# A change to a kernel

A Trainium2 kernel in raw Bass. Each change is traced through the code before it is run; then its result is given, and at the end why.

## The inputs

From the reference program:

~~~python
kernel_name = 'mk_xattn_seq_d4_seqx_r4_3291c4'
~~~

The reference program's inputs, by name, type and shape:

~~~text
x: float32 [16, 128, 256]
ctx_768: float32 [16, 128, 192]
mask_BxS2_if1: int32 [16, 128]
L0_xattn_ln1_g: float32 [256]
L0_xattn_ln1_b: float32 [256]
L0_xattn_a1_Wq: float32 [256, 1024]
L0_xattn_a1_Wk: float32 [256, 1024]
L0_xattn_a1_Wv: float32 [256, 1024]
L0_xattn_a1_Wo: float32 [1024, 256]
L0_xattn_a1_bo: float32 [256]
L0_xattn_ln2_g: float32 [256]
L0_xattn_ln2_b: float32 [256]
L0_xattn_a2_Wq: float32 [256, 1024]
L0_xattn_a2_Wk: float32 [192, 1024]
L0_xattn_a2_Wv: float32 [192, 1024]
L0_xattn_a2_Wo: float32 [1024, 256]
L0_xattn_a2_bo: float32 [256]
L0_xattn_ln3_g: float32 [256]
L0_xattn_ln3_b: float32 [256]
L0_xattn_ff_Wp: float32 [256, 2048]
L0_xattn_ff_bp: float32 [2048]
L0_xattn_ff_Wo: float32 [1024, 256]
L0_xattn_ff_bo: float32 [256]
L1_xattn_Wq: float32 [256, 2048]
L1_xattn_Wk: float32 [192, 2048]
L1_xattn_Wv: float32 [192, 2048]
L1_xattn_Wo: float32 [2048, 256]
L1_xattn_gamma: float32 [256]
L1_xattn_beta: float32 [256]
L2_xattn_Wq: float32 [256, 1024]
L2_xattn_Wk: float32 [192, 1024]
L2_xattn_Wv: float32 [192, 1024]
L2_xattn_Wo: float32 [1024, 256]
L2_xattn_bo: float32 [256]
L2_xattn_gamma: float32 [256]
L2_xattn_beta: float32 [256]
L3_xattn_Wq1: float32 [256, 1024]
L3_xattn_Wk1: float32 [256, 1024]
L3_xattn_Wv1: float32 [256, 1024]
L3_xattn_Wo1: float32 [1024, 256]
L3_xattn_bo1: float32 [256]
L3_xattn_Wq2: float32 [256, 1024]
L3_xattn_Wk2: float32 [192, 1024]
L3_xattn_Wv2: float32 [192, 1024]
L3_xattn_Wo2: float32 [1024, 256]
L3_xattn_bo2: float32 [256]
L3_xattn_Wp: float32 [256, 2048]
L3_xattn_bp: float32 [2048]
L3_xattn_W2: float32 [1024, 256]
L3_xattn_b2: float32 [256]
L3_xattn_g1: float32 [256]
L3_xattn_be1: float32 [256]
L3_xattn_g2: float32 [256]
L3_xattn_be2: float32 [256]
L3_xattn_g3: float32 [256]
L3_xattn_be3: float32 [256]
~~~

## The kernel

This version passes the check below. Parts that the changes do not touch are left out, as marked.

~~~python
from contextlib import ExitStack
import concourse.bass as bass
from concourse import mybir
ALU = mybir.AluOpType
ACT = mybir.ActivationFunctionType
F32 = mybir.dt.float32
F32R = mybir.dt.float32r
I32 = mybir.dt.int32
AX_X = mybir.AxisListType.X
P = 128
B = 16
D = 256
# ... lines 13 to 20 left out
GROUPS = B // 2
# ... lines 22 to 26 left out
SELF, CROSS, FF, L1 = "self", "cross", "ff", "l1"
KIND = [SELF, CROSS, FF, L1, CROSS, SELF, CROSS, FF]
LAST = len(KIND) - 1
L1PH = KIND.index(L1)
# ... lines 31 to 50 left out
QUADS = [{SELF: 8, CROSS: 8, FF: 0, L1: 4}[k] for k in KIND]
O_USES = [{SELF: 4, CROSS: 4, FF: 0, L1: 4}[k] for k in KIND]
PREP_USES = {SELF: 2, CROSS: 4, FF: 2, L1: 2}
A_CHUNKS = [{SELF: 6, CROSS: 6, FF: 4, L1: 0}[k] for k in KIND]
B_CHUNKS = [{SELF: 2, CROSS: 2, FF: 2, L1: 0}[k] for k in KIND]
def before(counts, ph):
    return sum(counts[:ph])
def attends(ph):
    return ph <= LAST and KIND[ph] in (SELF, CROSS)
# ... lines 60 to 62 left out
def projected(ph, g, left):
    after = later(ph, g, left, 1)
    return after if attends(ph) and attends(after[0]) else None
def prepared(ph, g, left):
    if attends(ph):
        after = later(ph, g, left, 2)
        return after if attends(after[0]) or left == 1 else None
    if KIND[ph] == L1:
        return (ph, g + 2) if left >= 2 else None if left else (ph + 1, 0)
    after = later(ph, g, left, 1)
    return None if after[0] in (L1PH, LAST + 1) and left == 0 else after
def prep_uses(group):
    return PREP_USES[KIND[group[0]]] if group else 0
def l1_order(left):
    if left == 0:
        return ["M0", "X0", "X1", "M1", "C0", "C1"]
    order = ["T0", "T1", "T2", "M0", "T3", "C0", "T4", "M1", "C1", "T5"]
    return order + ["X0", "X1"] if left >= 2 else order
def tail_order(nxt):
# ... lines 82 to 92 stand in the diff
    return 12 if KIND[ph] == L1 else 0
G_BASE = []
_n = 0
for _p in range(LAST + 1):
    G_BASE.append(_n + opening_uses(_p))
    _n = G_BASE[-1] + (GROUPS - 2) * body_uses(_p, LOOP) + body_uses(_p, 1) + body_uses(_p, 0)
G_BASE.append(_n)
assert all(n % 2 == 0 for n in G_BASE)
def uses_before(ph, g):
    if isinstance(g, int) and g == GROUPS - 1:
        return G_BASE[ph] + (GROUPS - 2) * body_uses(ph, LOOP) + body_uses(ph, 1)
    return G_BASE[ph] + g * body_uses(ph, LOOP)
def halves_before(ph, g):
# ... lines 106 to 113 stand in the diff
    return quads_before(ph, g) + QUADS[ph]
def o_before(ph, g):
    return GROUPS * before(O_USES, ph) + g * O_USES[ph]
def context_preps_before(ph, g):
# ... lines 118 to 123 stand in the diff
            return ctx.enter_context(nc.sbuf_tensor(name, shape, dt))
        def sem(name):
            return ctx.enter_context(nc.semaphore(name))
        X = sb("X", [P, B, D])
        XB = sb("XB", [P, 2, D])
# ... lines 129 to 133 left out
        hTh, hTl = sb("hTh", [P, 2, GT], F32R), sb("hTl", [P, 2, GT], F32R)
# ... lines 135 to 182 left out
        context_loaded = sem("context_loaded")
        mask_loaded = sem("mask_loaded")
        stored = sem("stored")
        ident_ready = sem("ident_ready")
        cb_zeroed = sem("cb_zeroed")
# ... lines 188 to 193 stand in the diff
        x_turned = sem("x_turned")
        c_turned = sem("c_turned")
        cu_copied = sem("cu_copied")
        turn_step = sem("turn_step")
        s_full = sem("s_full")
# ... lines 199 to 221 left out
        def rows_of(ph):
# ... lines 223 to 227 left out
            if KIND[ph] == L1:
# ... lines 229 to 242 left out
        RAW_DMAS = [{SELF: 4, CROSS: 8, FF: 2, L1: 3}[k] for k in KIND]
        def raw_due(ph):
            return 16 * (before(RAW_DMAS, ph + 1) - RAW_DMAS[0])
        def wa_due(ph, chunks):
            return before(A_CHUNKS, ph) + chunks
        def wb_due(ph, chunks):
            return before(B_CHUNKS, ph) + chunks
        def stacked(ph, c):
            return KIND[ph] == CROSS and c in (3, 5)
        PARAMS = 2
        def gh_due(ph, g, tiles):
            return GROUPS * 8 * sum(k == FF for k in KIND[:ph]) + 8 * g + tiles
# ... lines 255 to 270 left out
        def opens(g):
            return isinstance(g, int) and g == 0
        def opened(count):
            return not (isinstance(count, int) and count == 0)
        def groups(eng, body, ph):
            body(ph, 0, LOOP)
            with eng.Fori(1, GROUPS - 2) as g:
                body(ph, g, LOOP)
            body(ph, GROUPS - 2, 1)
            body(ph, GROUPS - 1, 0)
        @block.sync
        def _(sp):
            def load_weights(ph):
                for to, src in rows_of(ph):
                    sp.dma_start(to, src).then_inc(raw_loaded, 16)
            def load_context(ph, g):
                n = context_preps_before(ph, g)
                src = t["ctx_768"][bass.ds(2 * g, 2), :, :].rearrange("b p n -> p b n")
                if ph == L1PH and not opens(g):
                    sp.wait_ge(cu_copied, g)
                elif ph > 1 or not opens(g):
                    sp.wait_ge(c_turned, 2 * n)
                if ph == L1PH + 1 and opens(g):
                    sp.wait_ge(cu_copied, GROUPS)
                sp.dma_start(cRaw[:, :, 0:DC], src).then_inc(context_loaded, 16)
                sp.dma_start(cRaw[:, :, DC:2 * P], src[:, :, P:DC]).then_inc(context_loaded, 16)
            def body(ph, g, left):
                nxt = prepared(ph, g, left)
                if KIND[ph] == L1 and left:
                    load_context(ph, g + 1)
# ... lines 301 to 308 stand in the diff
            sp.dma_start(X[:, 0:2, :], xs[:, 0:2, :]).then_inc(x_loaded, 16)
            for n, ((to, src), loaded) in enumerate(zip(rows_of(0), first_loaded)):
                sp.dma_start(to, src).then_inc(loaded, 16)
                if n == 1:
                    sp.dma_start(X[:, 2:4, :], xs[:, 2:4, :]).then_inc(x_second_loaded, 16)
            sp.dma_start(X[:, 4:B, :], xs[:, 4:B, :]).then_inc(x_rest_loaded, 16)
            for ph in range(len(KIND)):
                if attends(ph) and ph and not attends(ph - 1):
                    load_context(ph, 1)
                if ph < LAST and ph + 1 != L1PH + 1:
                    if KIND[ph] != L1:
                        sp.wait_ge(wa_split, wa_due(ph, A_CHUNKS[ph]))
# ... lines 321 to 327 stand in the diff
                if ph == L1PH:
                    load_context(ph, 0)
                    sp.wait_ge(pre_turned, H1)
                    load_weights(ph + 1)
                    sp.wait_ge(pre_full, 2 * H1)
                    sp.dma_start(mask_row, t["mask_BxS2_if1"].rearrange("b n -> (b n)").unsqueeze(0)).then_inc(mask_loaded, 16)
                groups(sp, body, ph)
            sp.wait_ge(stored, 16 * GROUPS)
        @block.gpsimd
        def _(pool):
# ... lines 338 to 341 left out
            def low_part(ph, c):
                pool.wait_ge(wa_rounded, wa_due(ph, c + 1))
                to, off = (WAh, WAl) if stacked(ph, c) else (WAl, WAh)
                pool.tensor_tensor(to[:, chunk(c)], raw[:, chunk(c)], off[:, chunk(c)].bitcast(F32),
                                   ALU.subtract).then_inc(wa_split, 1)
# ... lines 347 to 353 left out
                p4 = Pr[:, i % 4, :].rearrange("p (h n) -> p h n", h=4)
                pool.tensor_tensor(p4, p4, rsum[:, i % 4, :].unsqueeze(2).to_broadcast([P, 4, P]),
                                   ALU.mult).then_inc(p_ready, 1)
            def body(ph, g, left):
                if attends(ph):
# ... lines 359 to 366 stand in the diff
                                       bo_rows[:, ph:ph + 1, :].to_broadcast([P, 2, D]), ALU.add).then_inc(xb_ready, 1)
                if KIND[ph] == FF:
                    if opens(g):
                        low_b(ph, 0)
                        low_b(ph, 1)
# ... lines 372 to 375 left out
                for i in range(QUADS[ph]):
                    if i > 1 or not attends(ph):
                        normalise(ph, g, i)
                    if opens(g) and attends(ph) and i in (3, 5):
# ... lines 380 to 385 left out
                if left == 0 and KIND[ph] == L1:
# ... lines 387 to 392 left out
            for ph in range(len(KIND)):
                if ph == 0:
                    for c in (4, 5):
                        pool.wait_ge(wa_split, c)
# ... lines 397 to 399 left out
        def _(act):
# ... lines 401 to 409 left out
            def turn_x_batch(ph, b, use, k):
                ps = psG[k]
                act.wait_ge(g_full, use + 1)
                if KIND[ph] == L1:
# ... lines 414 to 420 left out
            def turn_c_batch(ph, b, use, k):
                ps = psG[k]
                act.wait_ge(g_full, use + 1)
                if KIND[ph] == L1:
# ... lines 425 to 445 left out
            def drain_q(ph, u, use, k=0):
                act.wait_ge(g_full, use + 1)
                act.activation(Q[:, 2 * u:2 * u + 2, :], psG[k][:, :].rearrange("p (f n) -> p f n", f=2),
                               ACT.Copy, scale=Q_SCALE[ph]).then_inc(g_drained[k], 1)
# ... lines 450 to 452 left out
            def drain_k(u, use):
                act.wait_ge(g_full, use + 1)
                act.activation(K[:, 2 * u:2 * u + 2, :], psG[1][:, :].rearrange("p (f n) -> p f n", f=2),
                               ACT.Copy).then_inc(g_drained[1], 1)
            def drain_v(ph, half, use, weighed=0):
                act.wait_ge(g_full, use + 1)
                if opened(weighed):
                    act.wait_ge(pv_done, weighed)
                act.activation(V[:, 1, half * 512:(half + 1) * 512], psG[1][:, :], ACT.Copy,
                               scale=V_SCALE[ph]).then_inc(g_drained[1], 1)
            def project(ph, use):
                for u in range(4):
# ... lines 465 to 467 left out
                    if ph and u != 1:
                        act.wait_ge(g_full, G_BASE[ph] - opening_uses(ph))
                        round_chunk(ph, 3 + (u + 1) // 2)
                    drain_q(ph, u, use + u, u % 2)
                drain_k(1, use + 5)
                drain_k(3, use + 7)
                drain_v(ph, 0, use + 9)
                drain_v(ph, 1, use + 11)
            def attention(ph, g, left):
                ub, proj, nxt = uses_before(ph, g), projected(ph, g, left), prepared(ph, g, left)
                p0 = 12 if proj else 0
                for j in range(UNITS):
# ... lines 480 to 483 left out
                    if proj and j == 0:
                        drain_q(proj[0], 0, ub)
                    if proj and j == 1:
                        drain_k(1, ub + 3)
                    if proj and j == 2:
                        drain_q(proj[0], 3, ub + 6)
                    if proj and j == 3:
                        drain_v(proj[0], 0, ub + 9)
                    if j + 1 < UNITS:
                        exps(ph, g, 2 * j + 3, psS[1])
                    if proj and j == 0:
                        drain_q(proj[0], 1, ub + 2)
                    if proj and j == 1:
                        drain_q(proj[0], 2, ub + 4)
                    if proj and j == 2:
                        drain_k(3, ub + 7)
                    if opens(g) and j < 2:
                        round_b(ph, j)
                    if left == 0 and attends(ph + 1) and j < 2:
                        if j == 0:
                            act.wait_ge(g_full, uses_before(ph, g))
                        round_chunk(ph + 1, 4 + j)
                if left == 1:
                    act.wait_ge(raw_loaded, raw_due(ph + 1))
                    act.wait_ge(g_full, ub + 8)
                    round_chunk(ph + 1, 0)
                    round_chunk(ph + 1, 1)
                round_o(ph, g, 3)
                if proj:
# ... lines 513 to 522 stand in the diff
                        exps(*proj, n, psS[n])
            def mlp(ph, g, left):
                nxt, ub = prepared(ph, g, left), uses_before(ph, g)
                bias = hid_cols[:, list(HIDDEN_BIAS).index(ph), :]
                if opens(g):
                    act.wait_ge(params_loaded, 16 * PARAMS)
# ... lines 529 to 538 left out
                for m in range(1, 8):
                    gate(m)
                    if opens(g) and m in (1, 2):
# ... lines 542 to 546 left out
            def reassociated(ph, g, left):
                nxt, ub, qb = prepared(ph, g, left), uses_before(ph, g), quads_before(ph, g)
# ... lines 549 to 594 left out
            def drain_t(u, use, k):
                act.wait_ge(g_full, use + 1)
                act.activation(TT[:, 2 * u:2 * u + 2, :], psG[k][:, :].rearrange("p (m n) -> p m n", m=2),
                               ACT.Copy, scale=D1 ** -0.5).then_inc(g_drained[k], 1)
# ... lines 599 to 603 left out
            bodies = {SELF: attention, CROSS: attention, FF: mlp, L1: reassociated}
            for c in range(4):
                act.wait_ge(first_loaded[c // 2], 16)
                round_chunk(0, c)
                if c == 1:
                    act.wait_ge(norms_loaded, 16)
# ... lines 610 to 616 stand in the diff
                            act.wait_ge(pre_turned, n + 1)
                            if n >= 2:
                                act.wait_ge(pre_full, n - 1)
                            act.activation(Pr[:, 2 * s, :], psS[s][:, :], ACT.Copy).then_inc(pre_q, 1)
                        if n >= 1:
                            round_product(n - 1)
                    round_product(2 * H1 - 1)
                    turn_x(ph, 0, (G_BASE[ph] - 12, 0))
                    turn_c(ph, (G_BASE[ph] - 10, 0))
                    for u in range(6):
                        drain_t(u, G_BASE[ph] - 8 + u, u % 2)
                    turn_x(ph, 1, (G_BASE[ph] - 2, 0))
                    exps(ph, 0, 0, psS[0])
                if attends(ph) and opening_uses(ph):
                    prep = PREP_USES[KIND[ph]]
                    project(ph, G_BASE[ph] - prep - 12)
                    turn_x(ph, 1, (G_BASE[ph] - prep, 0))
                    if KIND[ph] == CROSS:
                        turn_c(ph, (G_BASE[ph] - 2, 0))
# ... lines 636 to 639 left out
        def _(dve):
            def moments_part(step, done, st, m, y, a, c, e, n):
                if n == 0:
                    dve.wait_ge(step, done)
                    dve.tensor_tensor(a[:, 0, :], st[:, :, 1], st[:, :, 4], ALU.add).then_inc(step, 1)
                    dve.tensor_tensor(a[:, 1, :], st[:, :, 1], st[:, :, 4], ALU.subtract).then_inc(step, 1)
                    dve.tensor_tensor(a[:, 2, :], st[:, :, 2], st[:, :, 5], ALU.add).then_inc(step, 1)
                elif n == 1:
# ... lines 648 to 650 left out
                    dve.tensor_scalar(c[:, 1, :], a[:, 2, :], 1.0 / D, EPS, ALU.mult, ALU.add).then_inc(step, 1)
                elif n == 2:
                    dve.wait_ge(step, done + 6)
                    dve.tensor_tensor(e, c[:, 0, :], c[:, 1, :], ALU.add).then_inc(step, 1)
# ... lines 655 to 657 left out
                elif n == 4:
                    dve.wait_ge(step, done + 8)
                    dve.tensor_scalar(y[:, 0, :].bitcast(I32), a[:, 0, :].bitcast(I32), -1.0, MAGIC, ALU.mult, ALU.add).then_inc(step, 1)
                else:
# ... lines 662 to 667 left out
                    else:
                        dve.scalar_tensor_tensor(y[:, k + 1, :], c[:, 0, :], 1.5, y[:, k, :], ALU.add, ALU.mult).then_inc(step, 1)
            NORM_PARTS = 16
            def norm_part(ph, g, n):
                done = LN_STEPS * norms_before(ph, g)
                if KIND[ph] == L1:
                    if n == 0:
                        for b in range(2):
                            dve.tensor_copy(Z[:, b:b + 1, :], X[:, bass.ds(2 * g + b, 1), :]).then_inc(z_ready, 1)
                elif n == 0:
                    for b in range(2):
                        dve.bn_stats(stats[:, b, :], X[:, bass.ds(2 * g + b, 1), :].rearrange("p b n -> p (b n)")).then_inc(ln_step, 1)
                elif n < NORM_PARTS - 1:
                    moments_part(ln_step, done + 2, stats, means[:, :], rstd, sa, sc, ve[:, :], n - 1)
                else:
                    dve.wait_ge(ln_step, done + LN_STEPS)
                    for b in range(2):
                        dve.tensor_scalar(Z[:, b:b + 1, :], X[:, bass.ds(2 * g + b, 1), :], means[:, b:b + 1], rstd[:, 3, b:b + 1],
                                          ALU.subtract, ALU.mult).then_inc(z_ready, 1)
            def normalise_tokens(ph, g):
                for n in range(NORM_PARTS):
                    norm_part(ph, g, n)
            def turn_x_batch(ph, g, b, use, k):
                r, done = 2 * (GROUPS * ph + g), 4 * norms_before(ph, g)
                ps, cols = psG[k], slice(b * P, (b + 1) * P)
                dve.wait_ge(g_full, use + 1)
                dve.wait_ge(x_turned, r + b + 1)
                if KIND[ph] == L1:
                    dve.tensor_tensor(hTl[:, :, cols], ps[:, 0:GT].rearrange("p (c n) -> p c n", c=2),
                                      hTh[:, :, cols].bitcast(F32), ALU.subtract).then_inc(g_drained[k], 1)
                    return
                for c in range(2):
                    dve.tensor_scalar(hTf[:, c, cols], ps[:, c * P:(c + 1) * P], norm_cols[:, ph, 0, c:c + 1],
                                      norm_cols[:, ph, 1, c:c + 1], ALU.mult, ALU.add).then_inc(turn_step, 1)
                dve.wait_ge(turn_step, done + 2 * b + 2)
                dve.tensor_tensor(hTl[:, :, cols], hTf[:, :, cols], hTh[:, :, cols].bitcast(F32),
                                  ALU.subtract).then_inc(g_drained[k], 1)
            def turn_c_batch(ph, g, b, use, k):
                ps, cols = psG[k], slice(b * P, (b + 1) * P)
                dve.wait_ge(g_full, use + 1)
                dve.wait_ge(c_turned, 2 * context_preps_before(ph, g) + b + 1)
                if KIND[ph] == L1:
                    dve.tensor_copy(cB[0:DB, b, 0, :], ps[0:DB, P:2 * P])
                    dve.tensor_copy(cB[DB:P, b, 1, :], ps[DB:P, P:2 * P]).then_inc(g_drained[k], 1)
                else:
                    dve.tensor_tensor(cTl[:, :, cols], ps[:, 0:GT].rearrange("p (c n) -> p c n", c=2),
                                      cTh[:, :, cols].bitcast(F32), ALU.subtract).then_inc(g_drained[k], 1)
# ... lines 715 to 720 left out
            def copy_context(g):
                if not opens(g):
# ... lines 723 to 726 left out
            def score_maxima(ph, g, i):
                dve.wait_ge(s_full, quads_before(ph, g) + i + 1)
                ps = l1_ps[i % 3] if KIND[ph] == L1 else psS[i % 2]
                maxima(ph, g, i, ps[:, :].rearrange("p (h n) -> p h n", h=4))
            def reciprocals(ph, g, i):
                dve.wait_ge(exp_done, quads_before(ph, g) + i + 1)
                dve.reciprocal(rsum[:, i % 4, :], esum[:, i % 4, :]).then_inc(rsum_ready, 1)
            def drain_turned(ph, g, i):
                dve.wait_ge(t_full, quads_before(ph, g) + i + 1)
                dve.tensor_copy(PT[:, i % 2, :], psT[i % 2][:, :]).then_inc(pt_ready, 1)
            def low_o(ph, g, o):
# ... lines 738 to 751 stand in the diff
                dve.wait_ge(g_full, use + 1)
                dve.tensor_copy(K[:, 2 * u:2 * u + 2, :], psG[k][:, :].rearrange("p (f n) -> p f n", f=2)).then_inc(g_drained[k], 1)
            def drain_v(ph, half, use, weighed=0):
                dve.wait_ge(g_full, use + 1)
                if opened(weighed):
                    dve.wait_ge(pv_done, weighed)
                dve.tensor_scalar(V[:, 0, half * 512:(half + 1) * 512], psG[0][:, :], V_SCALE[ph], None,
                                  ALU.mult).then_inc(g_drained[0], 1)
            def project(ph, use):
                if ph == 0:
                    dve.wait_ge(x_second_loaded, 16)
                for n in range(0, 5):
                    norm_part(ph, 1, n)
                drain_k(0, use + 4, 0)
                if ph:
                    low_chunk(ph, 5)
                for n in range(5, 8):
                    norm_part(ph, 1, n)
                drain_k(2, use + 6, 0)
                for n in range(8, 11):
                    norm_part(ph, 1, n)
                drain_v(ph, 0, use + 8)
                for n in range(11, NORM_PARTS):
                    norm_part(ph, 1, n)
                drain_v(ph, 1, use + 10)
            def attention(ph, g, left):
# ... lines 778 to 789 stand in the diff
                        score_maxima(ph, g, 2 * j + 3)
                    if j:
                        low_o(ph, g, j - 1)
# ... lines 793 to 827 stand in the diff
                bias = hid_cols[:, list(HIDDEN_BIAS).index(ph), :]
                if opens(g):
                    dve.wait_ge(params_loaded, 16 * PARAMS)
                own_writes(ph, g)
                for m in range(8):
# ... lines 833 to 835 left out
                    dve.scalar_tensor_tensor(Uf[:, m % 4, :], hidden_ps[m % 4][:, 0:GT], bias[:, m:m + 1], GE[:, m % 4, :],
                                             ALU.add, ALU.mult).then_inc(hidden_done, 1)
                    if nxt:
                        for n in range(3 * m, min(3 * m + 3, NORM_PARTS)):
                            norm_part(*nxt, n)
# ... lines 841 to 847 stand in the diff
                own_writes(ph, g)
                def low_u(i):
                    j, hi, lo = i % 2, U_hi[i // 2], U_lo[i // 2]
                    cols = slice(j * 512, (j + 1) * 512)
                    dve.wait_ge(u_rounded, 4 * g + i + 1)
# ... lines 853 to 857 left out
                def add_stream(b):
                    use = at(f"M{b}")
                    k = use % 2
                    if not opens(g):
                        dve.wait_ge(post_done, 2 * g)
                    dve.wait_ge(g_full, ub + use + 1)
                    dve.tensor_tensor(R1[:, b:b + 1, :], psG[k][:, 0:D].unsqueeze(1), X[:, bass.ds(2 * g + b, 1), :],
                                      ALU.add).then_inc(g_drained[k], 1)
                    dve.wait_ge(g_drained[k], halves_before(ph, g) + use // 2 + 1)
                    dve.bn_stats(pstats[:, b, :], R1[:, b, :]).then_inc(post_step, 1)
                def norms(start, end):
                    if nxt:
                        for n in range(start, end):
                            norm_part(*nxt, n)
                def last_norm(start, end):
                    if not opens(g):
                        for n in range(start, end):
                            post_part(g - 1, n)
                reciprocals(ph, g, 0)
                score_maxima(ph, g, 1)
                last_norm(0, 3)
                score_maxima(ph, g, 2)
                last_norm(3, 5)
                reciprocals(ph, g, 1)
                score_maxima(ph, g, 3)
                reciprocals(ph, g, 2)
# ... lines 884 to 886 left out
                reciprocals(ph, g, 3)
# ... lines 888 to 893 left out
                norms(0, 6)
                low_u(2)
                norms(6, 16)
# ... lines 897 to 903 left out
                if left:
                    turn_c_batch(ph, g + 1, 1, ub + at("C1"), 0)
                    copy_context(g + 1)
                    score_maxima(ph, g + 1, 0)
# ... lines 908 to 912 left out
            def post_part(g, n):
# ... lines 914 to 920 left out
                for b in range(2):
# ... lines 922 to 927 left out
                    else:
                        dve.wait_ge(post_step, done + 3 + b)
                        dve.tensor_tensor(X[:, bass.ds(2 * g + b, 1), :], R3[:, b:b + 1, :], bo_rows[:, 8:9, :],
                                          ALU.add).then_inc(post_done, 1)
# ... lines 932 to 934 left out
            def low_product(n):
                dve.wait_ge(pre_hi, n + 1)
                for (to, of), (hi, _) in zip(product_parts(WAl, n), product_parts(WAh, n)):
                    ins = dve.tensor_tensor(to, of, hi.bitcast(F32), ALU.subtract)
                ins.then_inc(pre_lo, 1)
            def low_chunk(ph, c):
                dve.wait_ge(wa_rounded, wa_due(ph, c + 1))
                to, off = (WAh, WAl) if stacked(ph, c) else (WAl, WAh)
                dve.tensor_tensor(to[:, chunk(c)], raw[:, chunk(c)], off[:, chunk(c)].bitcast(F32),
                                  ALU.subtract).then_inc(wa_split, 1)
            bodies = {SELF: attention, CROSS: attention, FF: mlp, L1: reassociated}
            dve.wait_ge(x_loaded, 16)
            normalise_tokens(0, 0)
            for c in range(4):
                low_chunk(0, c)
                if c == 1:
# ... lines 951 to 958 stand in the diff
                        dve.wait_ge(pre_turned, n + 1)
                        if n >= 2:
                            dve.wait_ge(pre_full, n - 1)
                        dve.tensor_copy(Pr[:, 2 * s + 1, 0:2 * DC], psO[s][:, 0:2 * DC]).then_inc(pre_k, 1)
                        if n >= 2:
# ... lines 964 to 969 left out
                    dve.tensor_scalar(ones_row[:, :], ident[0:1, :], 0.0, 1.0, ALU.mult, ALU.add).then_inc(ones_ready, 1)
                    turn_x(ph, 0, (G_BASE[ph] - 12, 0))
                    turn_c(ph, 0, (G_BASE[ph] - 10, 0))
# ... lines 973 to 976 left out
                    turn_x(ph, 1, (G_BASE[ph] - 2, 0))
                    score_maxima(ph, 0, 0)
                if ph == L1PH + 1:
                    dve.wait_ge(wa_split, wa_due(ph, 3))
                    for c in (3, 4):
                        low_chunk(ph, c)
                if attends(ph) and opening_uses(ph):
                    prep = PREP_USES[KIND[ph]]
                    project(ph, G_BASE[ph] - prep - 12)
                    turn_x(ph, 1, (G_BASE[ph] - prep, 0))
                    if KIND[ph] == CROSS:
# ... lines 988 to 993 stand in the diff
                        for n in range(POST_PARTS):
                            post_part(GROUPS - 1, n)
                groups(dve, bodies[KIND[ph]], ph)
        @block.tensor
        def _(pe):
# ... lines 999 to 1002 left out
            def bank_free(ph, g, k):
                pe.wait_ge(g_drained[k % 2], halves_before(ph, g) + k // 2)
            def turn_x_batch(ph, g, b, k, free):
                free(k)
                pe.wait_ge(z_ready, 2 * (GROUPS * ph + g) + b + 1)
                for c in range(2):
                    ins = pe.transpose(psG[k % 2][:, c * P:(c + 1) * P], Z[:, b, c * P:(c + 1) * P], ident[:, :])
                ins.then_inc(g_full, 1)
            def turn_c_batch(ph, g, b, k, free):
                if b == 0:
                    pe.wait_ge(context_loaded, 32 * (context_preps_before(ph, g) + 1))
                free(k)
                for c in range(2):
                    ins = pe.transpose(psG[k % 2][:, c * P:(c + 1) * P], cRaw[:, b, c * P:(c + 1) * P], ident[:, :])
                ins.then_inc(g_full, 1)
            def turn_x(ph, g, first, free):
                for b in range(2):
                    turn_x_batch(ph, g, b, first + b, free)
            def turn_c(ph, g, first, free):
                for b in range(2):
                    turn_c_batch(ph, g, b, first + b, free)
            def turn_probabilities(ph, g, i):
                qb = quads_before(ph, g)
                ps = psT[0 if KIND[ph] == L1 else i % 2]
                pe.wait_ge(p_ready, qb + i + 1)
                if KIND[ph] == L1 and i >= 1:
# ... lines 1029 to 1032 left out
            def project(ph, u, k, free, keys):
                context = KIND[ph] == CROSS and keys
                c0 = 2 * keys
                pe.wait_ge(wa_split, wa_due(ph, c0 + 2))
                free(k)
# ... lines 1038 to 1047 left out
                ins.then_inc(g_full, 1)
            def values(ph, b, half, k, free):
                cross = KIND[ph] == CROSS
                ps, tok = psG[k % 2][:, :], slice(b * P, (b + 1) * P)
                pe.wait_ge(wa_split, wa_due(ph, 6))
                free(k)
# ... lines 1054 to 1061 left out
                ins.then_inc(g_full, 1)
            def scores(ph, g, j):
                if ph or j or not opens(g):
# ... lines 1065 to 1075 left out
            def attention(ph, g, left):
                proj, nxt = projected(ph, g, left), prepared(ph, g, left)
                hb, qb, ob = halves_before(ph, g), quads_before(ph, g), o_before(ph, g)
                p0 = 12 if proj else 0
                def free(k):
                    bank_free(ph, g, k)
                def piece(k):
                    if proj and k < 8:
                        project(proj[0], k // 2, k, free, k % 2 == 1)
                    elif proj:
                        values(proj[0], k % 2, (k - 8) // 2, k, free)
                def weigh(j):
                    pe.wait_ge(pt_ready, qb + 2 * j + 2)
# ... lines 1089 to 1094 stand in the diff
                        for p in range(2):
                            for e in range(2):
                                at, h = (2 * b + p) * P, 4 * j + 2 * p + e
                                ins = pe.matmul(psO[j % 2][e * HD:(e + 1) * HD, at:at + P],
                                                V[:, b, h * HD:(h + 1) * HD], PT[:, e, at:at + P],
# ... lines 1100 to 1102 left out
                def merge(b):
                    pe.wait_ge(wb_split, wb_due(ph, B_CHUNKS[ph]))
                    pe.wait_ge(o_drained, ob + 3)
                    for f in range(PAIRS):
                        if f == 6:
                            pe.wait_ge(o_drained, ob + 4)
# ... lines 1109 to 1115 stand in the diff
                    if proj and opens(g) and opening_uses(ph) and j == 0:
                        pe.wait_ge(g_drained[1], hb)
                    piece(3 * j)
                    turn_probabilities(ph, g, 2 * j)
                    piece(3 * j + 1)
                    turn_probabilities(ph, g, 2 * j + 1)
                    piece(3 * j + 2)
# ... lines 1123 to 1140 stand in the diff
                        pe.wait_ge(hidden_done, gh_due(ph, g, m - 3))
                    for part in range(2):
                        for c in range(2):
                            at = (2 * c + part) * CH + m * P
                            ins = three(hidden_ps[m % 4][:, part * GT:(part + 1) * GT], WAh[:, at:at + P], WAl[:, at:at + P],
                                        hTh[:, c, :], hTl[:, c, :], c == 0, c == 1)
                    ins.then_inc(hidden_full, 1)
                if nxt:
# ... lines 1149 to 1161 stand in the diff
                ps = l1_ps[i % 3]
                if i == 0:
                    pe.wait_ge(mask_ready, g + 1)
                if i == 3:
                    pe.wait_ge(exp_done, quads_before(L1PH, g) + 1)
# ... lines 1167 to 1177 left out
            def reassociated(ph, g, left):
                nxt, hb = prepared(ph, g, left), halves_before(ph, g)
                qb, ob = quads_before(ph, g), o_before(ph, g)
                at = l1_order(left).index
                def free(k):
# ... lines 1183 to 1196 left out
                def merge(b):
                    k = at(f"M{b}")
                    free(k)
# ... lines 1200 to 1203 left out
                    ins.then_inc(g_full, 1)
                def next_tiles(u):
                    if left:
                        stream_by_a(u, at(f"T{u}"), free)
                if left:
                    pe.wait_ge(g_drained[1], hb - 1)
                else:
                    for k in (0, 1):
                        pe.wait_ge(g_drained[k], hb)
# ... lines 1213 to 1215 left out
                if left:
                    pe.wait_ge(g_drained[1], hb)
# ... lines 1218 to 1229 left out
                if left:
                    turn_c_batch(ph, g + 1, 0, at("C0"), free)
                else:
                    turn_x(*nxt, at("X0"), free)
                next_tiles(4)
                merge(1)
                if left:
                    turn_c_batch(ph, g + 1, 1, at("C1"), free)
                else:
                    turn_c(*nxt, at("C0"), free)
# ... lines 1240 to 1242 left out
                if left >= 2:
                    turn_x(*nxt, at("X0"), free)
            def stream_by_a(u, k, free):
                free(k)
# ... lines 1247 to 1251 left out
                ins.then_inc(g_full, 1)
            def products_of_weights():
                def turn(n):
                    h, s = n % H1, n % 2
                    if 2 <= n < H1:
                        pe.wait_ge(pre_q, n - 1)
                    if n >= 2:
                        pe.wait_ge(pre_k, n - 1)
                    if n == H1:
                        pe.wait_ge(big_loaded, 48)
                    for d in range(2):
                        at = h * D1 + d * P
                        if n < H1:
                            for c in range(2):
                                pe.transpose(psS[s][:, d * D + c * P:d * D + (c + 1) * P], raw_q1[:, c, at:at + P], ident[:, :])
                        w = raw_k1 if n < H1 else raw_v1
                        pe.transpose(psO[s][:, d * DC:d * DC + P], w[:, 0, at:at + P], ident[:, :])
                        ins = pe.transpose(psO[s][:, d * DC + P:(d + 1) * DC], w[0:DB, 1, at:at + P], ident[0:DB, 0:DB])
                    ins.then_inc(pre_turned, 1)
# ... lines 1271 to 1292 left out
                turn(0)
                for n in range(2 * H1):
                    if n + 1 < 2 * H1:
                        turn(n + 1)
                    product(n)
            bodies = {SELF: attention, CROSS: attention, FF: mlp, L1: reassociated}
            pe.wait_ge(ident_ready, 2)
            turn_x(0, 0, 0, lambda k: None)
            for ph in range(len(KIND)):
                if KIND[ph] == L1:
# ... lines 1303 to 1308 stand in the diff
                    def free(k):
                        pe.wait_ge(g_drained[k % 2], first + k // 2)
                    turn_c(ph, 0, 2, free)
                    free(3)
                    for u in range(6):
                        stream_by_a(u, 4 + u, free)
                    turn_x(ph, 1, 10, free)
# ... lines 1316 to 1318 left out
                if attends(ph) and opening_uses(ph):
                    first = (G_BASE[ph] - PREP_USES[KIND[ph]] - 12) // 2
                    def free(k):
                        pe.wait_ge(g_drained[k % 2], first + k // 2)
                    if ph == 0:
                        free(1)
                    for k in range(8):
                        project(ph, k % 4, k, free, k >= 4)
                    for k in range(8, 12):
                        values(ph, k % 2, (k - 8) // 2, k, free)
                    turn_x(ph, 1, 12, free)
                    if KIND[ph] == CROSS:
                        turn_c(ph, 1, 14, free)
# ... lines 1332 to 1354 left out
~~~

## The check

Each version is built for the chip and then run in the instruction-level simulator with its race detector on. The run must end, and the outputs must be finite and agree with the reference within bounds. A version can fail by a data race, a semaphore race, a deadlock, NaN or inf, wrong values, a read of memory that it has not written, or a refusal by the build. The simulator fills memory that was never written with NaN and refuses most reads of bytes that still belong to an earlier tile.

## Change 1, to the kernel above

~~~diff
--- before.py
+++ after.py
@@ -82,11 +82,12 @@
     if not nxt:
         return ["M0", "M1"]
     return ["X0", "M0", "X1", "C0", "M1", "C1"] if KIND[nxt[0]] == CROSS else ["X0", "M0", "X1", "M1"]
+def ring_places(order):
+    return [sum(u[0] != "M" for u in order[:n]) for n in range(len(order))]
 def body_uses(ph, left):
     if KIND[ph] == L1:
         return len(l1_order(left))
-    main = 2
-    return main + 12 * bool(projected(ph, 0, left)) + prep_uses(prepared(ph, 0, left))
+    return 12 * bool(projected(ph, 0, left)) + prep_uses(prepared(ph, 0, left))
 def opening_uses(ph):
     if attends(ph) and not (ph and attends(ph - 1)):
         return 12 + PREP_USES[KIND[ph]] + (PREP_USES[KIND[ph]] if ph == 0 else 0)
@@ -106,8 +107,6 @@
     if isinstance(g, int):
         return uses_before(ph, g) // 2
     return G_BASE[ph] // 2 + g * (body_uses(ph, LOOP) // 2)
-def halves_behind(ph, g):
-    return G_BASE[ph + 1] // 2 if isinstance(g, int) and g == GROUPS - 1 else halves_before(ph, g + 1)
 def quads_before(ph, g):
     return GROUPS * before(QUADS, ph) + g * QUADS[ph]
 def quads_behind(ph, g):
@@ -118,6 +117,8 @@
     return GROUPS * sum(k in (CROSS, L1) for k in KIND[:ph]) + g
 def norms_before(ph, g):
     return GROUPS * sum(k != L1 for k in KIND[:ph]) + g
+def merges_before(ph, g):
+    return 2 * norms_before(ph, 0 if KIND[ph] == L1 else g)
 def build(nc, t, out):
     with ExitStack() as ctx:
         def sb(name, shape, dt=F32):
@@ -188,6 +189,7 @@
         wa_rounded, wa_split = sem("wa_rounded"), sem("wa_split")
         wb_rounded, wb_split = sem("wb_rounded"), sem("wb_split")
         g_full = sem("g_full")
+        m_full, merged = sem("m_full"), sem("merged")
         g_drained = [sem("g_drained0"), sem("g_drained1")]
         ln_step = sem("ln_step")
         z_ready = sem("z_ready")
@@ -301,8 +303,7 @@
                 elif nxt and KIND[nxt[0]] == CROSS:
                     load_context(*nxt)
                 if ph == LAST:
-                    for k in (0, 1):
-                        sp.wait_ge(g_drained[k], halves_behind(ph, g))
+                    sp.wait_ge(merged, merges_before(ph, g) + 2)
                     sp.dma_start(out[bass.ds(2 * g, 2), :, :].rearrange("b p n -> p b n"),
                                  X[:, bass.ds(2 * g, 2), :]).then_inc(stored, 16)
             xs = t["x"].rearrange("b p n -> p b n")
@@ -321,7 +322,7 @@
                         sp.wait_ge(wb_split, wb_due(ph, B_CHUNKS[ph]))
                     load_weights(ph + 1)
                 if ph + 1 == L1PH:
-                    sp.wait_ge(g_full, uses_before(ph, 0))
+                    sp.wait_ge(m_full, merges_before(ph, 0))
                     sp.dma_start(raw_v1[:, 0, :], t["L1_xattn_Wv"][0:P, :]).then_inc(big_loaded, 16)
                     sp.dma_start(raw_v1[0:DB, 1, :], t["L1_xattn_Wv"][P:DC, :]).then_inc(big_loaded, 16)
                     sp.dma_start(raw_o1, t["L1_xattn_Wo"].rearrange("(c p) n -> p c n", p=P)).then_inc(big_loaded, 16)
@@ -359,8 +360,8 @@
                     normalise(ph, g, 0)
                     normalise(ph, g, 1)
                 if KIND[ph] != L1:
-                    for k in (0, 1):
-                        pool.wait_ge(g_drained[k], halves_before(ph, g))
+                    if opened(merges_before(ph, g)):
+                        pool.wait_ge(merged, merges_before(ph, g))
                     if ph == L1PH + 1:
                         pool.wait_ge(post_done, B)
                     pool.tensor_tensor(XB[:, :, :], X[:, bass.ds(2 * g, 2), :],
@@ -513,10 +514,11 @@
                     drain_v(proj[0], 1, ub + 11, quads_behind(ph, g))
                 if left == 1:
                     round_chunk(ph + 1, 2)
-                for n, use in enumerate(tail_order(nxt)):
+                order = tail_order(nxt)
+                for n, (use, k) in enumerate(zip(order, ring_places(order))):
                     if use[0] in "XC":
                         turn = turn_x_batch if use[0] == "X" else turn_c_batch
-                        turn(nxt[0], int(use[1]), ub + p0 + n, n % 2)
+                        turn(nxt[0], int(use[1]), ub + p0 + k, k % 2)
                     if n == 1 and left == 1:
                         round_chunk(ph + 1, 3)
                     if n < 2 and proj:
@@ -610,7 +612,7 @@
                     turn_x(0, 0, (0, 0))
             for ph in range(len(KIND)):
                 if KIND[ph] == L1:
-                    act.wait_ge(g_full, G_BASE[ph] - opening_uses(ph))
+                    act.wait_ge(m_full, merges_before(ph, 0))
                     for n in range(2 * H1):
                         s = n % 2
                         if n < H1:
@@ -738,14 +740,14 @@
                 dve.wait_ge(o_rounded, o_before(ph, g) + o + 1)
                 dve.tensor_tensor(o_parts(Ol, o), psO[o % 2][:, :].rearrange("p (b n) -> p b n", b=2),
                                   o_parts(Oh, o).bitcast(F32), ALU.subtract).then_inc(o_drained, 1)
-            def residual(ph, g, b, use, k):
-                dve.wait_ge(g_full, use + 1)
+            def residual(ph, g, b):
+                dve.wait_ge(m_full, merges_before(ph, g) + b + 1)
                 dve.wait_ge(xb_ready, norms_before(ph, g) + 1)
                 dve.tensor_tensor(X[:, bass.ds(2 * g + b, 1), :], psO[b][:, 0:D].unsqueeze(1), XB[:, b:b + 1, :],
-                                  ALU.add).then_inc(g_drained[k], 1)
+                                  ALU.add).then_inc(merged, 1)
             def own_writes(ph, g):
-                for k in (0, 1):
-                    dve.wait_ge(g_drained[k], halves_before(ph, g))
+                if opened(merges_before(ph, g)):
+                    dve.wait_ge(merged, merges_before(ph, g))
                 if ph == L1PH + 1:
                     dve.wait_ge(post_done, B)
             def drain_k(u, use, k=1):
@@ -778,12 +780,6 @@
                 ub, proj, nxt = uses_before(ph, g), projected(ph, g, left), prepared(ph, g, left)
                 p0 = 12 if proj else 0
                 own_writes(ph, g)
-                reciprocals(ph, g, 0)
-                reciprocals(ph, g, 1)
-                def norms(i):
-                    if nxt:
-                        norm_part(*nxt, 2 * i)
-                        norm_part(*nxt, 2 * i + 1)
                 for j in range(UNITS):
                     if j + 1 < UNITS:
                         score_maxima(ph, g, 2 * j + 2)
@@ -793,35 +789,39 @@
                     drain_turned(ph, g, 2 * j)
                     if j + 1 < UNITS:
                         reciprocals(ph, g, 2 * j + 2)
-                    if proj and j == 0:
-                        drain_k(0, ub + 1)
-                    norms(2 * j)
                     drain_turned(ph, g, 2 * j + 1)
                     if j + 1 < UNITS:
                         reciprocals(ph, g, 2 * j + 3)
+                    if proj and j == 0:
+                        drain_k(0, ub + 1)
                     if proj and j == 1:
                         drain_k(2, ub + 5)
                     if proj and j == 2:
                         drain_v(proj[0], 0, ub + 8)
-                    norms(2 * j + 1)
+                    if nxt:
+                        for n in range(4 * j, 4 * j + 4):
+                            norm_part(*nxt, n)
                 if proj:
                     drain_v(proj[0], 1, ub + 10, quads_behind(ph, g))
                 low_o(ph, g, 3)
                 if proj:
                     score_maxima(*proj, 0)
-                if left == 1:
-                    dve.wait_ge(wa_split, wa_due(ph + 1, 2))
-                    low_chunk(ph + 1, 2)
-                for n, use in enumerate(tail_order(nxt)):
+                    score_maxima(*proj, 1)
+                order = tail_order(nxt)
+                for use, k in zip(order, ring_places(order)):
                     b = int(use[1])
                     if use[0] == "M":
-                        residual(ph, g, b, ub + p0 + n, n % 2)
+                        residual(ph, g, b)
                     else:
                         turn = turn_x_batch if use[0] == "X" else turn_c_batch
-                        turn(*nxt, b, ub + p0 + n, n % 2)
-                    if n == 0 and proj:
-                        score_maxima(*proj, 1)
-                    if n == 3 and left == 1:
+                        turn(*nxt, b, ub + p0 + k, k % 2)
+                    if use == "X1" and proj:
+                        reciprocals(*proj, 0)
+                        reciprocals(*proj, 1)
+                    if use == "M0" and left == 1:
+                        dve.wait_ge(wa_split, wa_due(ph + 1, 2))
+                        low_chunk(ph + 1, 2)
+                    if use == "M1" and left == 1:
                         low_chunk(ph + 1, 3)
             def mlp(ph, g, left):
                 nxt, ub = prepared(ph, g, left), uses_before(ph, g)
@@ -841,7 +841,7 @@
                 if nxt:
                     turn_x(*nxt, (ub, 0))
                 for b in range(2):
-                    residual(ph, g, b, ub + prep_uses(nxt) + b, b)
+                    residual(ph, g, b)
             def reassociated(ph, g, left):
                 nxt, ub, qb = prepared(ph, g, left), uses_before(ph, g), quads_before(ph, g)
                 at = l1_order(left).index
@@ -951,8 +951,7 @@
                     turn_x(0, 0, (0, 0))
             for ph in range(len(KIND)):
                 if KIND[ph] == L1:
-                    for k in (0, 1):
-                        dve.wait_ge(g_drained[k], (G_BASE[ph] - opening_uses(ph)) // 2)
+                    dve.wait_ge(merged, merges_before(ph, 0))
                     normalise_tokens(ph, 0)
                     for n in range(2 * H1):
                         s = n % 2
@@ -988,6 +987,8 @@
                         turn_c(ph, 1, (G_BASE[ph] - 2, 0))
                     score_maxima(ph, 0, 0)
                     score_maxima(ph, 0, 1)
+                    for e in range(2):
+                        reciprocals(ph, 0, e)
                     if ph == 0:
                         dve.wait_ge(x_rest_loaded, 16)
                     if ph == L1PH + 1:
@@ -1089,6 +1090,8 @@
                     if j < 2:
                         pe.wait_ge(g_drained[j], hb)
                         pe.wait_ge(g_drained[1 - j], hb)
+                        if opened(merges_before(ph, g)):
+                            pe.wait_ge(merged, merges_before(ph, g))
                     else:
                         pe.wait_ge(o_drained, ob + j - 1)
                     for b in range(2):
@@ -1109,7 +1112,7 @@
                         o = slice(b * CH + f * P, b * CH + (f + 1) * P)
                         w = slice(f * D, (f + 1) * D)
                         ins = three(psO[b][:, 0:D], Oh[:, o], Ol[:, o], WBh[:, w], WBl[:, w], f == 0, f == PAIRS - 1)
-                    ins.then_inc(g_full, 1)
+                    ins.then_inc(m_full, 1)
                 for j in range(UNITS):
                     if j + 1 < UNITS:
                         scores(ph, g, j + 1)
@@ -1123,18 +1126,19 @@
                     weigh(j)
                 if proj:
                     scores(*proj, 0)
-                for n, use in enumerate(tail_order(nxt)):
+                order = tail_order(nxt)
+                for use, k in zip(order, ring_places(order)):
                     if use[0] == "M":
                         merge(int(use[1]))
                     else:
                         turn = turn_x_batch if use[0] == "X" else turn_c_batch
-                        turn(*nxt, int(use[1]), p0 + n, free)
+                        turn(*nxt, int(use[1]), p0 + k, free)
             def mlp(ph, g, left):
                 nxt, hb = prepared(ph, g, left), halves_before(ph, g)
                 def free(k):
                     bank_free(ph, g, k)
                 for k in (0, 1):
-                    pe.wait_ge(g_drained[k], hb - 1)
+                    pe.wait_ge(g_drained[k], hb)
                 pe.wait_ge(wa_split, wa_due(ph, 4))
                 for m in range(8):
                     if m >= 4:
@@ -1149,13 +1153,13 @@
                     turn_x(*nxt, 0, free)
                 pe.wait_ge(wb_split, wb_due(ph, B_CHUNKS[ph]))
                 for b in range(2):
-                    pe.wait_ge(g_drained[b], hb)
+                    pe.wait_ge(merged, merges_before(ph, g))
                     for m in range(8):
                         if b == 0:
                             pe.wait_ge(gl_done, gh_due(ph, g, m + 1))
                         o, w = slice(m * GT + b * P, m * GT + (b + 1) * P), slice(m * D, (m + 1) * D)
                         ins = three(psO[b][:, 0:D], Oh[:, o], Ol[:, o], WBh[:, w], WBl[:, w], m == 0, m == 7)
-                    ins.then_inc(g_full, 1)
+                    ins.then_inc(m_full, 1)
             def context_scores(g, i):
                 b, j = i // 2, i % 2
                 tok = slice(b * P, (b + 1) * P)
@@ -1303,6 +1307,7 @@
                     first = (G_BASE[ph] - opening_uses(ph)) // 2
                     for k in (0, 1):
                         pe.wait_ge(g_drained[k], first)
+                    pe.wait_ge(merged, merges_before(ph, 0))
                     products_of_weights()
                     pe.wait_ge(pre_lo, 2 * H1)
                     turn_x(ph, 0, 0, lambda k: None)
~~~

### Trace

1. Hunks in order.
 - `ring_places` added; `body_uses` loses its 2.
 - `halves_behind` removed; `merges_before` added.
 - Semaphores `m_full` and `merged` added.
 - SP output store waits `merged`; the SP load of `raw_v1`/`raw_o1` waits `m_full`.
 - Pool `XB` write waits `merged`.
 - ACT tail takes ring places; ACT L1 opening waits `m_full`.
 - DVE `residual` and `own_writes` move to the new semaphores.
 - DVE attention reorders `drain_k(0)`, the norm parts, `score_maxima(*proj, 1)`, the first two `reciprocals` and `low_chunk` 2 and 3. DVE `mlp`, L1 and attention openings follow.
 - PE `weigh`, `merge`, tail, `mlp` and L1 opening follow; these touch `psO`, `psG`, `hTh/hTl`.

2. Ring counts. For `X0 M0 X1 C0 M1 C1` the places are 0,1,1,2,3,3, so X0→0, X1→1, C0→2, C1→3. For `X0 M0 X1 M1`, X0→0 and X1→1. `p0` is 0 or 12 and prep is 0, 2 or 4, so every body is even and the `G_BASE` assert holds. ACT, DVE and PE all add the same place to the same base, with bank `k % 2`. Phase 0 opens with 16 uses: 0-1 for X, 2-13 projection, 14-15 for X. L1 keeps its own M uses inside `len(l1_order(left))`, and its merge still increments `g_full`. The ring agrees on all sides.

3. Merge counts. `merges_before(0,0)` = 0, (0,1) = 2, (1,0) = 16, (2,0) = 32, L1 = 48, (4,0) = 48, (7,7) = 110. Each non-L1 group gives two `m_full` increments, all from PE, and two `merged`, all from DVE. L1 gives none, matching 48 at phase 4. Each semaphore has one incrementing engine, so no wait can be met by a different source. The last store waits for 112, the total.

4. Could `psO` be overwritten before the residual reads it? `weigh(0)` and `weigh(1)` wait `merged >= merges_before(ph, g)`, both residuals of the previous group. In `mlp`, `pe.wait_ge(merged, merges_before(ph, g))` stands before each `psO[b]` matmul; for b=1 that is still the previous group, and `psO[1]` is a different bank from the one residual 0 reads. Inside a group, `merge` waits `o_drained` ob+3, then ob+4 at f == 6, before touching `psO[1]`. No collision follows.

5. `weigh` also needs V. The kept `g_drained` waits for `hb` still include all twelve projection drains of the previous body. `mlp` now waits `hb` in place of `hb - 1`. Formerly the last use on each bank was a merge; now it is X0 or X1, so `hb` is exactly what covers `hTh/hTl`. For phase 2, group 0, X was prepared in phase 1 group 6, and group 7 adds no uses, so `hb` is reachable.

6. Pool at phase 0, group 0: the skipped wait used to imply that X was loaded. Is `X[:, 0:2, :]` read unordered now? `normalise(ph, g, 0)` and `(ph, g, 1)` stand before it. Their opening wait is partly left out, but they multiply by `rsum`, whose producer signals `rsum_ready`. That producer is the DVE opening pair `reciprocals(ph, 0, e)`, issued after DVE waited `x_loaded` and after the ring drains the old wait named. Group 1 waits merged 2, from DVE past `x_second_loaded`; group 2 waits 4, from DVE past `x_rest_loaded`. XB reuse is closed by `merged`, and phase 4 keeps `post_done`.

7. DVE `own_writes` drops `g_drained`. X is rewritten by residuals only, and `merged` covers those. For `Z`, `hTf`, `hTl`, `cTl`: each turn waits `g_full`, PE reached that transpose through `free(k)`, and `free` waited the older `g_drained`. C1 after M1 is covered the same way. `Z` is rewritten only after DVE itself waited for both transposes.

8. `reciprocals` count. The opening gives 0 and 1 for phases 0 and 4; each tail with `proj` gives 0 and 1 of the next group, as `X1` is always in the order when `proj` exists: left 0 of phase 0 has nxt (1,1), left 1 always has one. Phases 1 and 6 with left 0 have no `proj`. The loop gives 2 to 7, so eight per group in order. Does the early write of `rsum[0]` and `rsum[1]` hit a Pool read? The last readers are quads 4 and 5; DVE has passed `drain_turned` of quad 7, which waits `t_full`, which follows `p_ready`. Closed.

9. Deadlock in the tail. PE issues `scores(*proj, 0)` before the tail, so `score_maxima` 1 has its input without needing X0. ACT does X0, `exps` 0, then at n == 1 `exps` 1, then X1; DVE asks for `exp_done` after X1. PE's merge 0 needs `o_drained` ob+4, which `low_o(ph, g, 3)` gives before the tail. No cycle.

10. Deadlock from `drain_k(0, ub + 1)` moved after `reciprocals(2j+3)`. The first PE need for bank 1 is piece 3, at j = 1. At j = 0 DVE needs transposes 0 and 1 and `exps` 3; ACT reaches `exps` 3 after `drain_q` of piece 0, and PE issues piece 0 first. Nothing there needs K drained.

11. `low_chunk` 2 now follows M0, after `wa_split` reaches chunk 2; chunk 3 follows M1. ACT rounded 2 before the tail and 3 at n == 1. The next phase's rounding of chunk 4 comes after ACT's `exps` 3 of the next group, which needs later DVE maxima, so chunk 3 is issued by DVE before Pool can count chunk 4. Pool's exact place is left out.

12. L1 entry. In phase 1 and phase 2, group 7 has merges as the last PE ring work, so `m_full` 32 and 48 mark the same instructions as the old `g_full` values. DVE and PE wait `merged` 48. For WB reuse in the attention phases, `round_b(ph, 0)` follows `drain_q` of piece 0, which PE issues after the former merges; the Trainium skill states that matmuls complete in program order. The body of `round_b` is left out.

13. Weighing: no fault found in counts, ordering or liveness. The riskiest new access is the Pool read of X at phase 0 group 0, closed by the preceding `normalise` calls and the added `reciprocals(ph, 0, e)`. The remaining doubt is in left-out lines that might still count merges on the ring. Forecast: the version is expected to pass.

Verdict before the run: it passes the check (chance of passing: 86 in 100).

### Result

The version failed with a data race.

~~~text
RaceCondition: Single-core race (core 0)
READ(hTh) without proper synchronization with prior op WRITE(hTh) which is Activation instruction #82, but this READ is only synchronized with Activation instructions through #81.
Prior Instruction I-1323 : ACT Activation wait:S[g_full]>=30 out=[dt.float32r@hTh_set+128:[[512, 128], [1, 128]]] in=[dt.float32@psG1_set:[[512, 128], [1, 128]], dt.float32@norm_cols_set+2:[[32, 128], [1, 1]], dt.float32@norm_cols_set:[[32, 128], [1, 1]], 0] func=ActivationFunctionType.Identity 
Current Instruction I-9173 :  PE Matmult wait:S[g_drained0]>=R[PE_tmp_9170] out=[dt.float32@psG0_set:[[512, 128], [1, 256]]] in=[dt.float32r@hTh_set:[[512, 128], [1, 256]], dt.float32r@WAh_set:[[6144, 128], [1, 128]]] start_tensor_calc=True stop_tensor_calc=False tile_size=(128, 128) tile_position=(0, 0) 
~~~

## Trying a fix

The message sets a PE matmul's read of all 256 columns of `hTh` against ACT's write at `hTh_set+128`. That write waits `g_full>=30`: with `G_BASE[0]` at 16 and twelve projection uses, use 29 is X1 of phase 0, group 0, turned through `psG1`. The reader, writing `psG0` after a `g_drained0` wait held in a register, fits `piece(0)` of a looped group.

In `X0 M0 X1 M1` X0 and X1 formerly both fell on bank 0, so `free(0)` covered both. The hunk using `ring_places` puts X1 on bank 1, which PE first waits for at `piece(1)`. The line before `piece(3 * j)` has the needed wait, but only for openings.

The repair must wait for `g_drained[1]` at `hb` before every `piece(0)`; widening that condition covers all attention phases. `mlp` already waits for both banks.

~~~diff
--- before.py
+++ after.py
@@ -1117,5 +1117,5 @@
                     if j + 1 < UNITS:
                         scores(ph, g, j + 1)
-                    if proj and opens(g) and opening_uses(ph) and j == 0:
+                    if proj and j == 0:
                         pe.wait_ge(g_drained[1], hb)
                     piece(3 * j)
~~~

DVE increments `g_drained[1]` for X1 only after `x_turned`, so the wait at `hb` orders both ACT's `hTh` write and DVE's `hTl` write before the projection. With `CROSS`, `hb` includes C1, whose drain belongs to the previous tail and needs nothing from `piece(0)`; `piece(1)` waits for the same count anyway. No new cycle or uncounted increment appears. Left-out lines that still rely on merges in the ring remain the main risk. Chance of passing: 86 in 100.

The patched version passed the check.

The run confirms that the wait cures the race on `hTh`; the patched version was not run on a chip. Where the projected group is CROSS it adds more order than needed, and the try's "must wait for `g_drained[1]` at `hb` before every `piece(0)`" is too strong there: C0 now sits on bank 0, DVE drains it after X1, and `free(0)` at `hb` counts that drain, so ACT's `hTh` write is already ordered before `piece(0)`. The added wait also holds `piece(0)` behind the drain of C1, which `project` with `keys` false does not need. The rest of the change stays, though no run tested its hunks alone. The printed lines show no further place to mend.

## Why change 1 failed

The rule that decides the case is that a wait on one bank's semaphore orders a read only behind what precedes the increments it counts; a drain on the other bank is covered only if a counted increment comes after it. After `X0 M0 X1 M1` the last drain that `free(0)` counts is now X0's, which precedes X1's. The Trainium skill's overview states that engines synchronise only through semaphores, so PE's program order alone cannot hold its read behind ACT's write.

Before the change M0's place did that work: it held the odd place between X0 and X1, which kept X1 on bank 0. At openings X1 already sat on bank 1, which is why the guard stood there. A chip could read stale columns (not run).

The trace in hindsight. Step 5 stopped too early. Its sentence "The kept `g_drained` waits for `hb` still include all twelve projection drains" is true for V, but those waits stand in `weigh(j)`, which runs after `piece(3 * j)` to `piece(3 * j + 2)`. They come too late for `piece(0)`. The step checked `hTh/hTl` against both banks only in `mlp`.

Step 2 recounted the places correctly, X1→1, and closed with "The ring agrees on all sides". It never compared the old place 2 with the new one, so the change of bank went unseen. Step 7 checked reuse by the writers of `hTl` and not PE's reads. Its "X is rewritten by residuals only" is false as well: `post_part` also writes X in L1, which the kept `post_done` wait in `own_writes` covers. Step 13 named the Pool read of X as the riskiest access, where the fault was PE's read of `hTh`.

The unchanged line `if proj and opens(g) and opening_uses(ph) and j == 0:` with `pe.wait_ge(g_drained[1], hb)` showed that X1 on bank 1 had been given its own wait.

Step 10's "first PE need for bank 1 is piece 3" is also wrong as worded. `piece(1)` already waits for bank 1, though too late for `piece(0)`; only the drain of piece 1 is first needed at piece 3.

To carry over. When uses are added to, removed from or moved in a ring of banks with one drained semaphore each, recompute the bank of every use. Then check that the first read of the drained buffer is ordered after every drain that fills part of it, by a wait on that drain's bank or by a wait that counts an increment ordered after that drain.
